# A change to a kernel

A Trainium2 kernel in raw Bass. Each change is traced through the code before it is run; then its result is given, and at the end why.

## The inputs

From the reference program:

~~~python
kernel_name = 'mk_early_fusion_d1_tok_img768_r4_623f56'
~~~

The reference program's inputs, by name, type and shape:

~~~text
x: float32 [32, 3, 112, 112]
txt: float32 [32, 32, 192]
L0_tok_pl_w: float32 [192, 3, 16, 16]
L0_tok_pl_b: float32 [192]
L0_tok_pl_dw: float32 [192, 1, 3, 3]
L0_tok_pl_pw: float32 [192, 192, 1, 1]
L0_tok_pl_pwb: float32 [192]
L0_tok_pg_w1: float32 [192, 768, 1, 1]
L0_tok_pg_b1: float32 [192]
L0_tok_pg_dw: float32 [192, 1, 3, 3]
L0_tok_pg_pw: float32 [192, 192, 1, 1]
L0_tok_pg_pwb: float32 [192]
L0_tok_pg_w2: float32 [192, 192, 1, 1]
L0_tok_pg_b2: float32 [192]
L0_tok_alpha: float32 [1, 192, 1, 1]
L0_tok_f1_dw: float32 [192, 1, 3, 3]
L0_tok_f1_pw: float32 [192, 192, 1, 1]
L0_tok_f1_pwb: float32 [192]
L0_tok_f2_dw: float32 [192, 1, 3, 3]
L0_tok_f2_pw: float32 [192, 192, 1, 1]
L0_tok_f2_pwb: float32 [192]
L0_tok_f3_dw: float32 [192, 1, 3, 3]
L0_tok_f3_pw: float32 [192, 192, 1, 1]
L0_tok_f3_pwb: float32 [192]
L0_tok_ln_g: float32 [192]
L0_tok_ln_b: float32 [192]
L0_tok_cls: float32 [1, 1, 192]
L0_attn_w_norm1: float32 [192]
L0_attn_W_in: float32 [384, 192]
L0_attn_W_gate: float32 [384, 192]
L0_attn_W_xproj: float32 [128, 384]
L0_attn_W_dt: float32 [384, 96]
L0_attn_b_dt: float32 [384]
L0_attn_A_log: float32 [384, 16]
L0_attn_D_skip: float32 [384]
L0_attn_W_out: float32 [192, 384]
L0_attn_w_ffn_norm: float32 [192]
L0_attn_W_up: float32 [512, 192]
L0_attn_W_gate_ffn: float32 [512, 192]
L0_attn_W_down: float32 [192, 512]
L0_ffn_ln1_g: float32 [192]
L0_ffn_ln1_b: float32 [192]
L0_ffn_in_proj_w: float32 [576, 192]
L0_ffn_in_proj_b: float32 [576]
L0_ffn_out_proj_w: float32 [192, 192]
L0_ffn_out_proj_b: float32 [192]
L0_ffn_ln2_g: float32 [192]
L0_ffn_ln2_b: float32 [192]
L0_ffn_router_w: float32 [8, 192]
L0_ffn_router_b: float32 [8]
L0_ffn_w1: float32 [8, 192, 768]
L0_ffn_b1: float32 [8, 768]
L0_ffn_w2: float32 [8, 768, 192]
L0_ffn_b2: float32 [8, 192]
~~~

## The kernel

This version passes the check below. Parts that the changes do not touch are left out, as marked.

~~~python
import itertools
from contextlib import ExitStack
import numpy as np
import concourse.bass as bass
from concourse import mybir
F32 = mybir.dt.float32
BF16 = mybir.dt.bfloat16
I32 = mybir.dt.int32
ALU = mybir.AluOpType
ACT = mybir.ActivationFunctionType
AX = mybir.AxisListType
B = 32
D = 192
HD = D // 2
# ... lines 15 to 17 left out
S = 1 + PATCHES + TXT
# ... lines 19 to 22 left out
class Own:
    def __init__(self, eng, sem, base=0):
        self.eng, self.sem, self.base, self.n = eng, sem, base, 0
# ... lines 26 to 29 left out
    def need(self, n):
        self.eng.wait_ge(self.sem, self.base + n)
class Stage:
    pass
def stack(base, *tensors):
    at = {}
    for name, size in tensors:
        at[name] = base
        base += -(-size // 32) * 32
    return at, base
# ... lines 40 to 63 left out
V_N = 129
CH = 4
IM = B // CH
NP = IM * PATCHES
# ... lines 68 to 78 left out
def tokenizer(nc, ctx, at, ps, H, vec, ident, eye, xcol, w_pl, w_pg, had, pw_mix, w96, vecs, pwb_row, lng_row, lnb_row, cls_row, txt):
    if True:
        def sb(name, shape, dt=F32):
            return nc.alloc_sbuf_tensor_at(name, shape, dt, offset=at[name])
        sems = []
        def sem(name):
            sems.append(ctx.enter_context(nc.semaphore(name)))
            return sems[-1]
# ... lines 87 to 98 left out
        L2 = sb("L2", [HD, 2, CH, NP])
# ... lines 100 to 104 left out
        TWO, PAIRS = ROW * GRID + PATCHES, IM // 2
        T0 = P1[0:TWO].rearrange("p k n -> p (k n)")[:, 0:CH * PAIRS * D].rearrange("p (b c) -> p b c", b=CH * PAIRS)
        rows = sb("rows", [TWO, 3, D])
# ... lines 108 to 144 left out
        def dw(eng, own, src, dst, tiles, c, col, done, given=None, read=None, tap=tap, parts=TAP_PARTS):
            part = src.shape[0]
            for k in tiles:
                if given is not None:
                    eng.wait_ge(*given(k))
                for t in range(9):
                    if t == 8 and read is not None:
                        eng.wait_ge(*read(k))
                    w = vec[0:part, col + 9 * k + t:col + 9 * k + t + 1]
                    for a, b in parts:
                        cols = slice(a * GRID, b * GRID)
                        acc = flat(psF[0:part, cols])
# ... lines 157 to 160 left out
                        else:
                            i = eng.scalar_tensor_tensor(flat(dst[:, k, cols]) if t == 8 else acc, tap(src, k, c, t, a, b), w, acc,
# ... lines 163 to 165 left out
            eng.sem_inc(done, 1)
# ... lines 167 to 195 left out
        def tensor(pe, tail):
# ... lines 197 to 233 left out
            for w in range(WAVES):
# ... lines 235 to 279 left out
                if w == WAVES - 2:
                    pe.wait_ge(s_r1, CH)
                    tail("first gates")
# ... lines 283 to 298 left out
        def scalar(act, tail):
# ... lines 300 to 303 left out
            for k, row in enumerate((pwb_row, lng_row, lnb_row)):
                act.dma_start(rows[:, k, :], row.rearrange("(a c) -> a c", a=1).broadcast_to([TWO, D])).then_inc(s_rows, 16)
# ... lines 306 to 347 left out
            for w in range(WAVES):
# ... lines 349 to 363 left out
                if w < CH:
# ... lines 365 to 368 left out
                    for k in range(2):
                        act.activation(L2[:, k, w, :], psA[0:HD, k, 0:NP], ACT.Identity,
# ... lines 371 to 403 left out
                if w == WAVES - 2:
                    tail("first gates")
                if w == CH - 2:
                    diagonals()
        def vector(v, tail):
# ... lines 409 to 416 left out
            def take_rows(c):
                for n in range(c * FILLS, (c + 1) * FILLS):
                    v.wait_ge(s_f[2], n + 1)
                    v.tensor_tensor(T0[:, 2 * n:2 * n + 2, :], f3_bank[n % 2].rearrange("p (j c) -> p j c", j=2),
                                    rows[:, 0:1, :].broadcast_to([TWO, 2, D]), ALU.add).then_inc(s_t0, 1)
# ... lines 422 to 428 left out
                for b in range(c * PAIRS, (c + 1) * PAIRS):
                    i = own.did(v.scalar_tensor_tensor(T0[:, b, :], T0[:, b, :], mv[:, b, 0:1], rows[:, 1, :], ALU.subtract, ALU.mult))
                own.need(i)
            def norm_rows(c):
                v.wait_ge(s_rs, c + 1)
                for b in range(c * PAIRS, (c + 1) * PAIRS):
                    i = v.scalar_tensor_tensor(T0[:, b, :], T0[:, b, :], rs[:, b:b + 1], rows[:, 2, :], ALU.mult, ALU.add)
# ... lines 436 to 473 left out
            tail("last rows")
            norm_rows(CH - 1)
        def gpsimd(g, tail):
            own = Own(g, s_ownp)
            def roots(c):
                g.wait_ge(s_mv, (c + 1) * PAIRS)
                a = slice(c * PAIRS, (c + 1) * PAIRS)
# ... lines 481 to 498 left out
            for w in range(WAVES):
# ... lines 500 to 514 left out
                if 0 <= w - 2 < CH:
                    c = w - 2
                    g.wait_ge(s_r2, c + 1)
                    for k in range(2):
                        i = g.tensor_tensor(by_images(PF[2], k, c), L2[:, k, c, :].rearrange("p (r i c) -> p r i c", i=IM, r=GRID),
# ... lines 520 to 528 left out
G = 4
N = G * S
ROUNDS = B // G
INNER = 384
NI = INNER // 128
STATE = 16
FFN = 512
NF = FFN // 128
EXPERTS = 8
TILES = B * S * 2 // 128 + EXPERTS - 1
RW = 208
CAP = -(-B * S // 128) * 128
BUCKET_ROWS = EXPERTS * CAP + 8 * 128
def at_least(eng, sem, value):
    if not isinstance(value, int) or value > 0:
        eng.wait_ge(sem, value)
HEADS = 12
DH = 16
DFF = 768
KF = DFF // 128
# ... lines 549 to 551 left out
def attention_front(nc, ctx, at, ps, H, vec, ident, w_qk, w_v, w_ao, w_r, rows_c, cst):
    def sb(name, shape, dt=F32):
        return nc.alloc_sbuf_tensor_at(name, shape, dt, offset=at[name])
    def sem(name):
        return ctx.enter_context(nc.semaphore(name))
# ... lines 557 to 560 left out
    kB = sb("kB", [128, 2, 3, G, 4, S]); V = sb("V", [S, 2, G, HEADS, DH + 1]); XS = sb("XS", [S, 2, G, RW]); inc = sb("c_inc", [S, EXPERTS, G + 1])
# ... lines 562 to 568 left out
    def loads(sp):
        for dst, src in ((wqk, w_qk), (wv, w_v), (wao, w_ao), (wr, w_r), (cs, cst)):
            sp.dma_start(dst[:], src).then_inc(s_w, 16)
        sp.dma_start(bro[:], rows_c.rearrange("(a n) -> a n", a=1).broadcast_to([S, 2 * D + EXPERTS])).then_inc(s_w, 16)
# ... lines 573 to 604 left out
    def project(pe, name, m_, done):
        for k in range(2):
            mm = pe.matmul(ps[:, BANKS[name], 0:N], wqk[:, k, m_, :], x2T[:, k, :], start=k == 0, stop=k == 1)
        mm.then_inc(done, 1)
# ... lines 609 to 628 left out
    def keep_keys(act, j, par, m_, place):
        act.wait_ge(s_k, j * 3 + (m_ + 1))
        for h in range(4):
            c = slice(32 * h, 32 * h + 32)
# ... lines 633 to 652 left out
def mamba(nc, ctx, block, at, ps, tok, fr, H, vec, ident, w_zg, w_x, w_dt, a_log, w_o, w_ug, w_dn, bc_d, xs):
    if True:
        def sb(name, shape, dt=F32):
            return nc.alloc_sbuf_tensor_at(name, shape, dt, offset=at[name])
        def sem(name):
            return ctx.enter_context(nc.semaphore(name))
        mv = sb("b_mv", [S, B, 2]); root = sb("b_root", [S, 2, B]); nb = sb("b_nb", [S, 2, B]); negm = sb("b_negm", [S, B])
        st = sb("b_st", [S, IM, 6]); r1, r12, nb1, nb12 = root[:, 0, :], root[:, 1, :], nb[:, 0, :], nb[:, 1, :]
        wzg = sb("wzg", [128, 3, INNER]); wx = sb("wx", [128, NI, 128]); wdt = sb("wdt", [HD, INNER])
        wo = sb("wo", [128, NI, D]); wug = sb("wug", [128, 3, FFN]); wdn = sb("wdn", [128, NF, D])
        A = sb("A", [128, NI, STATE])
        zero = sb("b_zero", [128, RW])
        s_w = sem("b_w"); s_wA = sem("b_wA"); s_wo = sem("b_wo"); s_wug = sem("b_wug"); s_cst = sem("b_cst"); s_zero = sem("b_zs"); s_zf = sem("b_zf")
# ... lines 666 to 671 stand in the diff
        sg = sb("sg", [128, 2, N]); z = sb("z", [128, 2, NI * N]); dtin = sb("dtin", [HD, N])
# ... lines 673 to 679 stand in the diff
        ss = sb("b_ss", [S, G]); ms = sb("b_ms", [S, G]); rr = sb("b_rr", [S, G])
        SIDE, SIDE0, BANK_A, BANK_S, BANK_Y = 2, 6, 0, 2, 4
        HALF = NI * N // 2
        s_A = sem("b_A"); s_A2 = sem("b_A2"); s_r1 = sem("b_r1s")
        s_hn = sem("b_hn"); s_tr = sem("b_tr"); s_hT = sem("b_hT"); s_gt = sem("b_gt"); s_zi = sem("b_zi")
        s_sg = sem("b_sg"); s_z = sem("b_z"); s_xp = sem("b_xp"); s_dtin = sem("b_dtin")
# ... lines 686 to 692 stand in the diff
        hs = ps[:, BANK_S:BANK_S + 2, :].rearrange("p a b -> p (a b)")[:, 0:NI * N]
        PIECES = ((0, 0, 0, N), (0, 1, N, HALF), (1, 1, HALF, 2 * N), (1, 2, 2 * N, 3 * N))
        def f2(t):
            return t.rearrange("p a b -> p (a b)")
        SIDE_TILES = [("O0", 0, s_x1, 2, 1), ("O1", 0, s_x1, 2, 2), ("RT0", 1, s_hT, 2, 1), ("RT1", 1, s_hT, 2, 2),
                      ("RG0", 1, s_z, 3, 1), ("RI0", 1, s_z, 3, 1), ("RG1", 1, s_z, 3, 2), ("RI1", 1, s_z, 3, 2),
                      ("RG2", 1, s_z, 3, 3), ("RI2", 1, s_z, 3, 3), ("X", 1, s_dtin, 1, 1),
                      ("PT0", 0, s_hfT, 2, 1), ("PT1", 0, s_hfT, 2, 2), ("D0", 1, s_xd, 3, 1), ("D1", 1, s_xd, 3, 2),
                      ("D2", 1, s_xd, 3, 3), ("G0", 0, s_av, 4, 1), ("U0", 0, s_av, 4, 1),
                      ("G1", 0, s_av, 4, 2), ("U1", 0, s_av, 4, 2), ("G2", 0, s_av, 4, 3), ("U2", 0, s_av, 4, 3),
# ... lines 703 to 707 left out
        WIDE.update(N0=BANK_Y, N1=BANK_Y + 1)
# ... lines 709 to 712 left out
        def program(engine, scan_first, step, pre, post, ending, side_first=False, done=(), late=lambda: None):
# ... lines 714 to 722 left out
            for s in range(STATE):
                if s not in done:
# ... lines 725 to 728 left out
            late()
# ... lines 730 to 735 left out
                turn(last, 1, s, True, True, False)
            ending(last)
        @block.sync
        def _(sp):
            def tail(point):
                if point == "stages over":
                    for dst, src in ((wzg, w_zg), (wx, w_x), (wdt, w_dt)):
                        sp.dma_start(dst[:], src).then_inc(s_w, 16)
                if point == "last sums":
# ... lines 745 to 750 stand in the diff
                sp.wait_ge(s_BCs, j + 1)
                if j >= 2:
                    sp.wait_ge(s_bx, (j - 1) * STATE)
# ... lines 754 to 763 stand in the diff
                    sp.wait_ge(s_zero, 1)
# ... lines 765 to 777 stand in the diff
            def free(name, mine, other):
                n = PLACE[name]
                side = SIDE_TILES[n][1]
                for back in range(1, len(SIDE_TILES) // SIDE + 1):
                    k = n - SIDE * back
                    _, kind, s_free, per, at = SIDE_TILES[k]
                    index = mine if kind == side else other
                    if index is None:
                        continue
                    if k < 0:
# ... lines 788 to 791 left out
            def turn(src, names, done, mine, other):
                for k in range(2):
# ... lines 794 to 796 left out
                    mm.then_inc(done, 1)
            def pair(banks, w, x, m, done):
                c_ = slice(m * 128, (m + 1) * 128)
                for k in range(2):
                    pe.matmul(ps[:, banks[k], 0:N], w[:, k, c_], x[:, 0, :], start=True, stop=False)
                for k in range(2):
                    half = slice(64 * k, 64 * k + 64)
                    pe.matmul(ps[:, banks[k], 0:N], w[half, 2, c_], x[half, 1, :], start=False, stop=True).then_inc(done[k], 1)
            def step_size(name, m, j, other):
                free(name, j, other)
                pe.matmul(ps[:, bank(name), 0:N], wdt[:, m * 128:(m + 1) * 128], dtin[:], start=True, stop=True).then_inc(s_dtp, 1)
            def pre(j, par, s, other):
                if s == 2:
                    pe.wait_ge(s_hn, j + 1)
                    turn(hn, ("RT0", "RT1"), s_tr, j, other)
                if s in (3, 4, 5):
# ... lines 813 to 817 left out
                    pair((bank(f"RG{m}"), bank(f"RI{m}")), wzg, hT, m, (s_gt, s_zi))
                if s == 6:
                    pe.wait_ge(s_z, j * 3 + 3)
                    free("X", j, other)
                    for k in range(NI):
                        mm = pe.matmul(ps[:, bank("X"), 0:N], wx[:, k, :], z[:, par, k * N:(k + 1) * N],
                                       start=k == 0, stop=k == NI - 1)
# ... lines 825 to 831 left out
            def post(p, par, s, other):
                if s == 1:
                    pe.wait_ge(s_xl, (p + 1) * G)
                    for h in range(2):
                        free(f"O{h}", p, other)
                        pe.matmul(ps[0:S, bank(f"O{h}"), 0:2 * D], ident[0:S, 0:S], xl[:, par, 2 * h:2 * h + 2, :], start=True, stop=False)
                        if h == 0:
                            pe.wait_ge(s_y, p + 1)
                        for q in range(2):
                            c = (2 * h + q) * S
                            for k in range(NI):
                                mm = pe.matmul(ps[0:S, bank(f"O{h}"), q * D:(q + 1) * D], y[:, k * N + c:k * N + c + S], wo[:, k, :],
                                               start=False, stop=q == 1 and k == NI - 1)
# ... lines 845 to 864 left out
                            free(f"N{h}", p, other)
                        pe.matmul(ps[0:S, wide(f"N{h}", p), 0:2 * D], ident[0:S, 0:S], x1[:, 2 * h:2 * h + 2, :], start=True, stop=False)
                        for q in range(2):
                            c = (2 * h + q) * S
                            for k in range(NF):
                                mm = pe.matmul(ps[0:S, wide(f"N{h}", p), q * D:(q + 1) * D], av[:, k, c:c + S], wdn[:, k, :],
                                               start=False, stop=q == 1 and k == NF - 1)
                        mm.then_inc(s_dn, 1)
            def first():
                pe.wait_ge(tok.s_t0, CH * IM // 4)
# ... lines 875 to 888 stand in the diff
                mm.then_inc(s_ys, 1)
            def step(i, par, s, last):
                add_y(i, par, s)
            def late():
                pe.wait_ge(s_wo, 32)
                pe.wait_ge(s_wug, 16)
            EARLY = (2, 3, 4)
            def tail(point):
                for s in {"first gates": (2, 3), "second gates": (4,)}[point]:
                    pre(0, 0, s, None)
# ... lines 899 to 921 left out
            program(pe, first, step, pre, post, ending, side_first=True, done=EARLY, late=late)
        @block.scalar
        def _(act):
            def keep_turned(dst, names, v_, done, kept, j):
                high = slice(64, 128)
                act.wait_ge(done, j * 2 + 1)
                act.activation(dst[:, 0, :], ps[:, bank(names[0]), 0:N], ACT.Identity, bias=0.0, scale=vec[:, v_:v_ + 1]).then_inc(kept, 1)
                act.wait_ge(done, j * 2 + 2)
                for rows in (high, slice(0, 64)):
                    a = act.activation(dst[rows, 1, :], ps[high, bank(names[1]), 0:N], ACT.Identity, bias=0.0, scale=vec[high, v_ + 1:v_ + 2])
# ... lines 932 to 935 left out
            def softplus_in(j, m):
                act.wait_ge(s_dtp, j * 3 + (m + 1))
                act.activation(rl[:, m, :], ps[:, bank(f"D{m}"), 0:N], ACT.Relu, bias=vec[:, V_B_DT + m:V_B_DT + m + 1])
                act.activation(ax[:, m, :], ps[:, bank(f"D{m}"), 0:N], ACT.Abs, bias=vec[:, V_B_DT + m:V_B_DT + m + 1]).then_inc(s_xd, 1)
            def logarithm(j):
                act.wait_ge(s_u, j + 1)
                act.activation(f2(lnw[:]), f2(u[:]), ACT.Ln, bias=1.0).then_inc(s_c1, 1)
            def pre(j, par, s, other):
                if s == 1:
                    if isinstance(j, int) and j == 0:
                        act.wait_ge(s_r1, 1)
                    for q in range(G):
                        h_, b = rows_of(j, q)
                        a = act.activation(hn[:, q, :], h_, ACT.Identity, bias=nb12[:, b], scale=r12[:, b])
                    a.then_inc(s_hn, 1)
                if s == 2:
                    keep_turned(hT, ("RT0", "RT1"), V_H_NORM, s_tr, s_hT, j)
                if s in (3, 4, 5):
# ... lines 954 to 957 left out
                    act.activation(sg[:, m % 2, :], ps[:, bank(f"RG{m}"), 0:N], ACT.Tanh, scale=0.5).then_inc(s_sg, 1)
                if s == 6:
                    act.wait_ge(s_xp, j + 1)
                    at_least(act, s_bd, j * 16)
                    act.activation(BCs[:], ps[96:96 + 2 * STATE, bank("X"), 0:N], ACT.Copy).then_inc(s_BCs, 1)
                    act.activation(dtin[:], ps[0:HD, bank("X"), 0:N], ACT.Copy).then_inc(s_dtin, 1)
# ... lines 964 to 966 left out
                if s == 9:
                    softplus_in(j, 2)
                    act.wait_ge(s_xd, j * 3 + 3)
                    act.activation(f2(u[:]), f2(ax[:]), ACT.Exp, scale=-1.0).then_inc(s_u, 1)
# ... lines 971 to 1008 left out
            def decays(i, par, t):
                for h, parts in ((0, ((0, 0, G, 0), (1, 0, G // 2, N))), (1, ((1, G // 2, G, 0), (2, 0, G, N // 2)))):
                    at_least(act, s_scan, 2 * (i * STATE + t) + (h - 1))
# ... lines 1012 to 1018 left out
                    a.then_inc(s_ab, 1)
            def first():
# ... lines 1021 to 1029 left out
            def drain(p):
                act.wait_ge(s_ys, p * STATE + STATE)
                act.activation(y[:].rearrange("p (a n) -> p a n", a=2), ps[:, BANK_Y:BANK_Y + 2, 0:HALF], ACT.Copy).then_inc(s_y, 1)
            def step(i, par, s, last):
# ... lines 1034 to 1037 left out
                if s == 3 and isinstance(i, int) and i == 0:
                    act.wait_ge(s_bx, 1)
                    for m in range(NI):
                        a = act.activation(skip[:, m, :], ident[:], ACT.Copy, scale=vec[:, V_DSKIP + m:V_DSKIP + m + 1])
                    a.then_inc(s_skip, 1)
            def late():
                act.wait_ge(s_r1, CH)
            def tail(point):
                for s in {"first gates": (1, 2, 3), "second gates": (4,)}[point]:
# ... lines 1047 to 1068 left out
            program(act, first, step, pre, post, ending, side_first=True, done=(1, 2, 3, 4), late=late)
        @block.vector
        def _(v):
# ... lines 1072 to 1074 left out
            def chunk_stats(c):
                a = slice(c * IM, (c + 1) * IM)
# ... lines 1077 to 1088 left out
            def pre(j, par, s, other):
                if s in (3, 4, 5):
# ... lines 1091 to 1093 left out
                    v.scalar_tensor_tensor(z[:, par, m * N:(m + 1) * N], sg[:, m % 2, :], 1.0, ps[:, bank(f"RI{m}"), 0:N],
                                           ALU.add, ALU.mult).then_inc(s_z, 1)
                if s == 10 and isinstance(j, int) and j == 0:
                    v.wait_ge(s_u, 1)
                    v.tensor_scalar(f2(ax[:]), f2(u[:]), 1.0, -1.0, ALU.add, ALU.add).then_inc(s_w1, 1)
                    v.wait_ge(s_w1, 1)
                    v.tensor_tensor(f2(ax[:]), f2(u[:]), f2(ax[:]), ALU.subtract).then_inc(s_sp, 1)
                    v.wait_ge(s_sp, 1)
                    v.tensor_tensor(f2(ax[:]), f2(ax[:]), f2(rl[:]), ALU.add).then_inc(s_sp, 1)
# ... lines 1103 to 1105 left out
                    v.tensor_tensor(f2(dt[:, par]), f2(ax[:]), f2(lnw[:]), ALU.add).then_inc(s_dt, 1)
                    v.wait_ge(s_dt, 1)
                    v.tensor_tensor(f2(dtz[:, par]), f2(dt[:, par]), z[:, par, :], ALU.mult).then_inc(s_dtz, 1)
            def post(p, par, s, other):
                if s in (10, 11, 12, 13):
                    m = s - 10
                    v.wait_ge(s_th, p * 4 + (m + 1))
                    v.scalar_tensor_tensor(th[:, m % 2, :], th[:, m % 2, :], 1.0, ps[:, wide(f"G{m}", p), 0:N], ALU.add, ALU.mult).then_inc(s_tv, 1)
                    v.wait_ge(s_tv, p * 4 + (m + 1))
                    v.wait_ge(s_up, p * 4 + (m + 1))
                    v.scalar_tensor_tensor(av[:, m, :], th[:, m % 2, :], 0.5, ps[:, wide(f"U{m}", p), 0:N], ALU.mult, ALU.mult).then_inc(s_av, 1)
            def scan(i, t):
                for h in range(2):
# ... lines 1119 to 1125 stand in the diff
            def first():
                v.sem_inc(s_left, 1)
                scan(0, 0)
# ... lines 1129 to 1137 stand in the diff
                if point == "last but one taps":
                    v.wait_ge(tok.s_cls, 32)
                    chunk_stats(0)
                    v.wait_ge(s_w, 48)
                    v.tensor_scalar(wzg[:, 1, :], wzg[:, 1, :], 0.5, None, ALU.mult)
                    v.tensor_scalar(wzg[64:128, 2, :], wzg[64:128, 2, :], 0.5, None, ALU.mult).then_inc(s_cst, 1)
                if point == "last wave":
                    v.wait_ge(tok.s_lr, CH - 1)
                    pre(0, 0, 3, None)
                if point == "last taps":
                    pre(0, 0, 4, None)
                if point == "last rows":
# ... lines 1150 to 1176 left out
            program(v, first, step, pre, post, ending, done=(3, 4, 5, 6))
        @block.gpsimd
        def _(g):
            def chunk_roots(c):
                a = slice(c * IM, (c + 1) * IM)
# ... lines 1182 to 1184 left out
                g.tensor_tensor(nb[:, :, a], root[:, :, a], negm[:, a].rearrange("p (a b) -> p a b", a=1).broadcast_to([S, 2, IM]),
                                ALU.mult).then_inc(s_r1, 1)
            def pre(j, par, s, other):
                if s in (10, 11) and isinstance(j, int) and j == 0:
                    return
                if s == 10:
                    g.tensor_scalar(f2(ax[:]), f2(u[:]), 1.0, -1.0, ALU.add, ALU.add).then_inc(s_w1, 1)
                    g.wait_ge(s_w1, j + 1)
                    g.tensor_tensor(f2(ax[:]), f2(u[:]), f2(ax[:]), ALU.subtract).then_inc(s_sp, 1)
                    g.wait_ge(s_sp, j * 2 + 1)
                    g.tensor_tensor(f2(ax[:]), f2(ax[:]), f2(rl[:]), ALU.add).then_inc(s_sp, 1)
                if s == 11:
                    g.wait_ge(s_c1, j + 1)
                    g.wait_ge(s_sp, j * 2 + 2)
                    g.tensor_tensor(f2(dt[:, par]), f2(ax[:]), f2(lnw[:]), ALU.add).then_inc(s_dt, 1)
                    g.wait_ge(s_dt, j + 1)
                    g.tensor_tensor(f2(dtz[:, par]), f2(dt[:, par]), z[:, par, :], ALU.mult).then_inc(s_dtz, 1)
            def post(p, par, s, other):
                if s == 4:
                    g.wait_ge(s_ms, p + 1)
                    g.tensor_tensor(rr[:], ms[:], nh[:, 0, 0:G], ALU.pow).then_inc(s_rr, 1)
                if s == 6:
                    g.wait_ge(s_hf, p + 1)
                    for k in range(2):
                        n = g.tensor_tensor(x1[:, 2 * k:2 * k + 2, :], x1[:, 2 * k:2 * k + 2, :],
                                            H[:, bass.ds(p * G + 2 * k, 2), :], ALU.add)
# ... lines 1211 to 1217 stand in the diff
                p = (par + t // STATE) % 2
                g.tensor_tensor(Bx[:, t % RING], dtz[:, p],
                                BC[:, t % STATE // GROUP, 0, t % GROUP, :].rearrange("p (a n) -> p a n", a=1).broadcast_to([128, NI, N]),
                                ALU.mult).then_inc(s_bx, 1)
            def first():
                g.wait_ge(tok.s_tapped, CH)
                g.wait_ge(tok.s_dwf[2], CH)
                g.sem_inc(s_left, 1)
                for t in range(AHEAD):
# ... lines 1227 to 1229 left out
                    g.wait_ge(s_u, i + 2)
                if not last or s + AHEAD < STATE:
                    inputs(i, par, s + AHEAD)
            def tail(point):
                chunk_roots(0)
            g.memset(nh[:], -0.5).then_inc(s_nh, 1)
            g.wait_ge(s_nh, 1)
            tok.gpsimd(g, tail)
            for c in range(1, CH):
# ... lines 1239 to 1244 stand in the diff
                post(last, 1, 4, None)
                post(last, 1, 6, None)
                fr.roots(g, 1)
                fr.roots(g, 2)
            program(g, first, step, pre, post, ending)
        left = Stage()
        left.s_H, left.s_add = s_H, s_add
        return left
K_NORM, K_PICK, K_RANK, K_GATES, K_PLACE = 8, 7, 13, 6, 4
FIRST = 12
HANDED = 7
FULL_ROUNDS = 4
assert (FULL_ROUNDS * G * S * 2 - EXPERTS * 127) // 128 >= FIRST
def attention(nc, ctx, block, at, ps, fr, left, H, out, xs, W1, W2, te, to, ident, vec, w1d, w2d, b1d, b2d):
    if True:
        def sb(name, shape, dt=F32):
            return nc.alloc_sbuf_tensor_at(name, shape, dt, offset=at[name])
        def sem(name):
            return ctx.enter_context(nc.semaphore(name))
# ... lines 1264 to 1280 left out
        le_rest = sb("c_le2", [1, TILES + 1 - FIRST, EXPERTS]); XS_more = [sb("XS3", [S, G, RW]), sb("XS2", [S, G, RW])]
# ... lines 1282 to 1295 left out
        ex = experts(nc, ctx, at, ps, out, W1, W2, te, to, ident, vec, xs, s_s, s_tab, s_b2)
# ... lines 1297 to 1326 left out
        def _(sp):
# ... lines 1328 to 1338 left out
            sp.dma_start(ex.b2[:], b2d.rearrange("(a e) d -> a e d", a=1).broadcast_to([128, EXPERTS, D])).then_inc(s_b2, 16)
# ... lines 1340 to 1352 left out
            for done in s_late:
                sp.wait_ge(done, 16 * 2 * G)
# ... lines 1355 to 1358 left out
        def _(pe):
# ... lines 1360 to 1371 left out
            def turn(src, names, done, i):
                for k in range(2):
# ... lines 1374 to 1377 left out
                    mm.then_inc(done, 1)
            def project(name, m_, done, j):
# ... lines 1380 to 1382 left out
                mm.then_inc(done, 1)
# ... lines 1384 to 1424 left out
            def step(i, par, q):
                g = i * G + q
                if behind(i, q, 0):
# ... lines 1428 to 1430 left out
                    at_least(pe, s_E, g)
# ... lines 1432 to 1439 left out
                if behind(i, q, 2):
# ... lines 1441 to 1446 left out
                    at_least(pe, s_x3, i * G + (q - 3))
# ... lines 1448 to 1566 left out
        def _(v):
# ... lines 1568 to 1573 left out
            def step(i, par, q):
                if behind(i, q, 0):
# ... lines 1576 to 1579 left out
                    at_least(v, s_pt, i * G + (q - 1))
                    for a in range(2):
                        n = v.tensor_tensor(E[:, q % 2, 6 * a:6 * a + 6, :], sc[:, a],
                                            mx[:, q % 2, 6 * a:6 * a + 6].rearrange("p (h a) -> p h a", a=1).broadcast_to([S, 6, S]),
                                            ALU.subtract)
                    n.then_inc(s_E, 1)
                if behind(i, q, 2):
# ... lines 1587 to 1591 left out
                    v.tensor_tensor(ao[:, c % 2], o[:, :, 0:DH], rc[:, c % 2].rearrange("p (h a) -> p h a", a=1).broadcast_to([S, HEADS, DH]),
# ... lines 1593 to 1605 left out
                if behind(i, q, 3):
# ... lines 1607 to 1609 left out
                    if c == 0:
                        at_least(v, s_add, r - 1)
# ... lines 1612 to 1634 left out
            def norm(p, par, q):
                if q == 3:
# ... lines 1637 to 1647 left out
                    assert n == K_NORM, n
            ie = iota_e.rearrange("p (a e) -> p a e", a=1).broadcast_to(W)
            def col(a):
                return a.rearrange("p (b a) -> p b a", a=1).broadcast_to(W)
# ... lines 1652 to 1662 left out
            def pick(p):
# ... lines 1664 to 1667 left out
                v.tensor_tensor(L[:], ps[0:S, bank("LG"), 0:G * EXPERTS].rearrange("p (b e) -> p b e", b=G),
                                bro[:, 2 * D:].rearrange("p (a e) -> p a e", a=1).broadcast_to(W), ALU.add).then_inc(s_L, 1)
# ... lines 1670 to 1678 left out
                assert own.n == K_PICK, own.n
            def rank(p):
# ... lines 1681 to 1693 left out
                assert own.n == K_RANK - K_GATES, own.n
            def gates(p):
# ... lines 1696 to 1705 left out
                assert own.n == K_GATES, own.n
            def offsets(p):
# ... lines 1708 to 1710 left out
                v.tensor_tensor(sl[:], ps[0:S, bank("PX"), 0:G * EXPERTS].rearrange("p (e q) -> p q e", q=G),
                                first_row.rearrange("p (a e) -> p a e", a=1).broadcast_to(W), ALU.add).then_inc(s_sl, 1)
            def place(p):
# ... lines 1714 to 1721 left out
                assert n == K_PLACE, n
# ... lines 1723 to 1730 left out
            def which_experts(first, number, le):
                TW = [1, number, EXPERTS]
                do(v.tensor_tensor(le[:], ct[:].rearrange("p (a e) -> p a e", a=1).broadcast_to(TW),
                                   iota_t[0:1, 0:number].rearrange("p (t a) -> p t a", a=1).broadcast_to(TW), ALU.is_le))
                do(v.tensor_reduce(tf[:, 0:number], le[:], AX.X, ALU.add))
                own.did(v.tensor_scalar(te[:, first:first + number], tf[:, 0:number], float(EXPERTS - 1), None, ALU.min))
                do(v.tensor_tensor(le[:], le[:], hop[:].rearrange("p (a e) -> p a e", a=1).broadcast_to(TW), ALU.mult))
            def which_rows(first, number, le, starts):
# ... lines 1739 to 1742 left out
                do(v.tensor_copy(to[:, first:first + number], tf[:, 0:number]))
# ... lines 1744 to 1798 left out
        def _(g):
            g.wait_ge(s_w, 16 * 6)
            g.wait_ge(s_r1, 3)
            def scatter(p, c, ks=(0, 1)):
                for k in ks:
                    g.indirect_dma_start(out=xs, out_offset=bass.IndirectOffsetOnAxis(ap=slot[:, p % 2, k, c:c + 1], axis=0),
# ... lines 1805 to 1857 left out
            t.done()
def experts(nc, ctx, at, ps, out, W1, W2, te, to, ident, vec, xs, s_s, s_tab, s_b2):
    if True:
        def sb(name, shape, dt=F32):
            return nc.alloc_sbuf_tensor_at(name, shape, dt, offset=at[name])
        def sem(name):
            return ctx.enter_context(nc.semaphore(name))
        xg = sb("xg", [128, 2, RW]); xT = sb("xT", [128, 2, 2, 128]); b1 = sb("e_b1", [128, KF, EXPERTS]); wh = sb("wh", [128, 4, DFF // 2]); hb = sb("hb", [128, 2, DFF])
        hT = sb("hT_", [128, 2, KF, 128]); yb = sb("yb", [128, 2, D]); yt = sb("yt", [128, 4, D]); b2 = sb("b2", [128, EXPERTS, D])
# ... lines 1867 to 1870 left out
        s_ht = sem("e_ht"); s_hT = sem("e_hT"); s_y = sem("e_y"); s_yb = sem("e_yb"); s_yt = sem("e_yt"); s_add = sem("e_add")
# ... lines 1872 to 1875 left out
        def rest_of(engine, step, first):
            for j in range(first, FIRST + 4):
# ... lines 1878 to 1887 left out
        def loads(sp):
            t = Stage()
            def load(j, p):
                row = sp.value_load(to[0:1, bass.ds(j, 1)] if not isinstance(j, int) else to[0:1, j:j + 1],
                                    min_val=0, max_val=BUCKET_ROWS - 128)
                sp.dma_start(xg[:, p, :], xs[bass.ds(row, 128), :]).then_inc(s_xg[p], 16)
# ... lines 1894 to 1905 left out
        def tensor(pe):
# ... lines 1907 to 1910 left out
            def turn(j, p):
                pe.wait_ge(s_xg[p], per_slot(j, p))
                if not isinstance(j, int) or j >= 3:
                    at_least(pe, s_xT, j)
# ... lines 1915 to 1917 left out
            def up(j, p4, e):
# ... lines 1919 to 1921 left out
                at_least(pe, s_ge, j)
# ... lines 1923 to 1925 left out
                for h in range(2):
                    half = slice(64 * h, 64 * h + 64)
# ... lines 1928 to 1930 left out
            def flip(j, p):
                pe.wait_ge(s_ge, j + 1)
                at_least(pe, s_hT, j)
# ... lines 1934 to 1936 left out
            def down(j, p, e, between):
                pe.wait_ge(s_hT, j + 1)
                at_least(pe, s_yb, j)
                for k in range(KF):
                    if k == 1:
                        between()
                    mm = pe.matmul(ps[:, Y, 0:D], hT[:, p, k, :], W2[:, k, bass.ds(e, 1), :].rearrange("p a n -> p (a n)"),
                                   start=k == 0, stop=k == KF - 1)
                mm.then_inc(s_y, 1)
# ... lines 1946 to 1963 left out
        def scalar(act):
            t = Stage()
            def affine(j, p):
                act.wait_ge(s_tx, j + 1)
                high = slice(64, 128)
                act.activation(xT[:, p, 0, :], ps[:, turned(j), 0:128], ACT.Identity, bias=vec[:, V_E_B:V_E_B + 1], scale=vec[:, V_E_G:V_E_G + 1])
                for rows in (high, slice(0, 64)):
                    a = act.activation(xT[rows, p, 1, :], ps[high, turned(j), 128:256], ACT.Identity,
# ... lines 1972 to 1979 left out
            def hidden(j, p):
# ... lines 1981 to 1987 left out
                for k in range(KF):
                    a = act.activation(hT[:, p, k, :], ps[:, FLIPPED + k // 3, (k % 3) * 128:(k % 3 + 1) * 128], ACT.Gelu,
# ... lines 1990 to 2002 left out
        def vector(v):
# ... lines 2004 to 2014 left out
            def affine(j, p):
                v.wait_ge(s_tx, j + 1)
                high = slice(64, 128)
                v.tensor_scalar(xT[:, p, 0, :], ps[:, turned(j), 0:128], vec[:, V_E_G:V_E_G + 1], vec[:, V_E_B:V_E_B + 1], ALU.mult, ALU.add)
                for rows in (high, slice(0, 64)):
                    a = v.tensor_scalar(xT[rows, p, 1, :], ps[high, turned(j), 128:256], vec[high, V_E_G + 1:V_E_G + 2],
                                        vec[high, V_E_B + 1:V_E_B + 2], ALU.mult, ALU.add)
                a.then_inc(s_xT, 1)
            def step(j, p4):
# ... lines 2024 to 2036 left out
                if is_tile(j - 1):
                    n = (p4 + 3) % 4
                    v.wait_ge(s_y, j)
# ... lines 2040 to 2051 left out
        def gpsimd(g):
# ... lines 2053 to 2060 left out
            def done():
# ... lines 2062 to 2065 left out
            t.add, t.done, t.high_rows = add, done, high_rows
# ... lines 2067 to 2076 left out
def _two_thirds(a):
    import numpy as np
    a = np.asarray(a).reshape(192)
    return np.stack([a[0:128], np.concatenate([a[128:192], a[128:192]])], axis=1)
def _paired(first, second):
    import numpy as np
    first, second = np.asarray(first).T, np.asarray(second).T
    return np.stack([first[0:128], second[0:128], np.concatenate([first[128:192], second[128:192]])], axis=1)
def _mixed(loc, g):
    import numpy as np
    loc, g = np.asarray(loc).reshape(192, -1), np.asarray(g).reshape(192, -1)
    return np.stack([loc[0:128], np.concatenate([loc[128:192], g[128:192]]), g[0:128]], axis=1)
# ... lines 2089 to 2104 left out
def _layout(x):
# ... lines 2106 to 2114 left out
    a["w96"] = np.stack([t[n].reshape(192, 192).T.reshape(2, 96, 192)
# ... lines 2116 to 2126 left out
    a["cls_row"] = np.broadcast_to(t["tok_cls"].reshape(1, 192), (32, 192))
    a["txt"] = t["txt"]
    rows = lambda w, p: w.T.reshape(-1, p, w.shape[0]).transpose(1, 0, 2)
    a["w_zg"] = _paired(t["attn_W_gate"], t["attn_W_in"])
    wx = t["attn_W_xproj"]
    a["w_x"] = rows(wx, 128)
    a["w_dt"] = t["attn_W_dt"].T
    a["a_log"] = t["attn_A_log"].reshape(3, 128, 16).transpose(1, 0, 2)
    a["w_o"] = rows(t["attn_W_out"], 128)
    a["w_ug"] = _paired(t["attn_W_gate_ffn"], t["attn_W_up"])
    a["w_dn"] = rows(t["attn_W_down"], 128)
    a["eye"] = np.eye(128, dtype=f32)
    wq, wk, wv = t["ffn_in_proj_w"].reshape(3, 192, 192)
    a["w_qk"] = rows(np.concatenate([_heads(wq), _heads(wk)]), 96).reshape(96, 2, 6, 128)
    a["w_v"], a["w_ao"], a["w_r"] = rows(wv, 96), rows(t["ffn_out_proj_w"], 96), rows(t["ffn_router_w"], 96)
# ... lines 2142 to 2148 left out
    before = np.triu(np.ones((s, s), f32), 1)
    keep = np.ones((8, 5), f32)
    keep[:, 0] = 0
    wide = lambda v: np.broadcast_to(v.reshape(1, -1), (s, v.size))
    token = 128 + np.arange(32)[None, :] * s + np.arange(s)[:, None]
    a["cst"] = np.concatenate([before, np.ones((s, s), f32), wide(np.arange(8, dtype=f32)), wide(np.arange(8, dtype=f32) * CAP),
                               wide(keep), token.astype(f32), wide(np.arange(49, dtype=f32))], axis=1)
    return {k: np.ascontiguousarray(v) for k, v in a.items()}
def places(base):
    F, NS = 4, 3 * N * 4
    shared, base = stack(-(-base // 32) * 32, ("vec", V_N * F), ("b_id", 128 * F), ("te", (TILES + 1) * F),
                         ("to", (TILES + 1) * F))
    pad, half = PADN * F, NP * 2 * F
    dense = 2 * IM * ROW * GRID * F
    early, over = stack(base, ("wp", 6 * D * F), ("hd", 2 * PIX * F), ("wc", KT * 2 * D * F), ("pwm", 3 * D * F), ("xc", 2 * KT * NP * F),
                        ("D1", 3 * NP * F), ("LS", half), ("G2", half), ("TG", half), ("PF0", 2 * pad), ("PF1", 2 * pad))
# ... lines 2165 to 2177 stand in the diff
    rest, top = stack(late["prod"], ("dt", 2 * NS), ("dtz", 2 * NS), ("xl", 2 * G * D * F))
    assert top <= late["DF0"]
    states, top = stack(top, ("hc", 4 * NS))
    assert top <= late["rows"]
    post, top = stack(top, ("y", NS), ("x1", G * D * F), ("hf", G * D * F), ("hfT", 2 * N * F), ("th", 2 * N * F), ("av", NF * N * F),
                      ("wug", 4 * FFN * F), ("b_zero", RW * F), ("b_ss", G * F), ("b_ms", G * F), ("b_rr", G * F))
    assert top <= end
    stats, _ = stack(end, ("b_st", IM * 6 * F), ("b_mv", B * 2 * F), ("b_root", 2 * B * F), ("b_nb", 2 * B * F), ("b_negm", B * F),
                     ("b_nh", 2 * IM * F))
    small = G * F
    table = G * EXPERTS * F
    front, top = stack(base, ("wqk", 12 * 128 * F), ("wv", 2 * D * F), ("wao", 2 * D * F), ("wr", 2 * EXPERTS * F),
                       ("bro", (2 * D + EXPERTS) * F), ("c_cst", (2 * S + 2 * EXPERTS + EXPERTS * (G + 1) + B + TILES + 1) * F), ("qb", 3 * F),
                       ("c_turned", G * D * F), ("x2T", 2 * N * F), ("qT", 2 * NS), ("V", 2 * G * HEADS * (DH + 1) * F),
                       ("c_mv", 2 * B * F), ("c_root", 2 * B * F), ("c_stats", 6 * B * F), ("c_nh", 2 * B * F))
    assert top <= first["BC"]
    routing, top = stack(top, ("c_x", 2 * D * F), ("ao", 2 * D * F), ("aoT", 4 * S * F), ("XN", 2 * G * D * F),
                         *((name, table) for name in ("c_L", "c_eq", "c_t", "c_l2", "c_sel0", "c_sel1", "c_gt0", "c_gt1", "c_sl")),
                         *((name, small) for name in ("c_ms", "c_rr", "c_m0", "c_m1", "c_it", "c_d", "c_e2", "c_gs0", "c_gs1")),
                         ("c_st", G * 6 * F), ("c_mg", G * 2 * F), ("c_sf", 2 * G * F), ("c_slot", 4 * G * F), ("c_ni", EXPERTS * F),
                         ("c_nt", EXPERTS * F), ("c_ct", EXPERTS * F), ("c_hop", EXPERTS * F), ("c_tf", (TILES + 1) * F),
# ... lines 2199 to 2205 stand in the diff
                       ("tail", 4 * (EXPERTS + 1) * F), ("dest", 4 * F))
    assert top <= heads["kB"] + 12 * N * F
    tiles2, top = stack(heads["kB"] + 12 * N * F, ("hb", 2 * DFF * F), ("hT_", 2 * KF * 128 * F), ("XS2", G * RW * F))
    assert top <= heads["XS"]
    table_, top = stack(front["wqk"], ("XS3", G * RW * F), ("c_le2", (TILES + 1 - FIRST) * EXPERTS * F))
    assert top <= front["wv"]
    table1, top = stack(front["c_stats"], ("c_le1", FIRST * EXPERTS * F), ("c_fl", EXPERTS * F), ("c_t1", EXPERTS * F))
    assert top <= front["c_nh"]
    at = {}
    for part in (shared, early, late, first, scan, more, rest, states, post, stats, front, routing, heads, heads2, w_experts, tiles, tiles2, table_, table1):
        at.update(part)
    return at
def program(nc, io):
    xs = nc.dram_tensor("buckets", (BUCKET_ROWS, RW), F32, kind="Internal").ap()
    bc_d = nc.dram_tensor("bc_rows", (2, 2 * STATE, N), F32, kind="Internal").ap()
    with nc.sbuf_tensor("H", [S, B, D], F32) as H:
        with ExitStack() as ctx, ExitStack() as tok_ctx:
# ... lines 2223 to 2230 left out
            left = mamba(nc, ctx, block, at, ps, tok, fr, H, vec, ident, io["w_zg"], io["w_x"], io["w_dt"], io["a_log"], io["w_o"],
                         io["w_ug"], io["w_dn"], bc_d, xs)
# ... lines 2233 to 2237 left out
            attention(nc, ctx, block, at, ps, fr, left, H, io["out"], xs, W1, W2, te, to, ident, vec, io["w1d"], io["w2d"], io["b1d"], io["b2d"])
# ... lines 2239 to 2249 left out
~~~

## The check

Each version is built for the chip and then run in the instruction-level simulator with its race detector on. The run must end, and the outputs must be finite and agree with the reference within bounds. A version can fail by a data race, a semaphore race, a deadlock, NaN or inf, wrong values, a read of memory that it has not written, or a refusal by the build. The simulator fills memory that was never written with NaN and refuses most reads of bytes that still belong to an earlier tile.

## Change 1, to the kernel above

~~~diff
--- before.py
+++ after.py
@@ -666,6 +666,8 @@
         s_own = sem("b_own"); s_left = sem("b_left"); s_var = sem("b_var"); s_root = sem("b_roots"); s_nh = sem("b_nhs"); nh = sb("b_nh", [S, 2, IM])
         RING = 4
         GROUP = 4
+        PARTS = (1, 1, 2, 2)
+        SKIP = 9
         LONG = 4
         AHEAD = 3
         xl = sb("xl", [S, 2, G, D]); hn = sb("hn", [S, G, D]); hT = sb("hT", [128, 2, N])
@@ -673,7 +675,7 @@
         BCs = sb("BCs", [2 * STATE, N])
         rl = sb("rl", [128, NI, N]); ax = sb("ax", [128, NI, N]); u = sb("u", [128, NI, N]); lnw = sb("lnw", [128, NI, N])
         dt = sb("dt", [128, 2, NI, N]); dtz = sb("dtz", [128, 2, NI, N])
-        BC = sb("BC", [128, STATE // GROUP, 2, GROUP, N]); Bx = sb("Bx", [128, RING, NI, N])
+        BC = sb("BC", [128, STATE // GROUP, 2, GROUP, N]); CL = sb("CL", [128, GROUP, N]); Bx = sb("Bx", [128, RING, NI, N])
         hc = sb("hc", [128, LONG, NI, N]); skip = sb("skip", [128, NI, 128])
         y = sb("y", [128, NI * N]); x1 = sb("x1", [S, G, D]); hf = sb("hf", [S, G, D]); hfT = sb("hfT", [128, 2, N])
         th = sb("th", [128, 2, N]); av = sb("av", [128, NF, N])
@@ -686,7 +688,7 @@
         s_BCs = sem("b_BCs"); s_bd = sem("b_bd"); s_BC = [sem(f"b_BC{g}") for g in range(STATE // GROUP)]
         s_dtp = sem("b_dtp"); s_xd = sem("b_xd"); s_u = sem("b_u")
         s_w1 = sem("b_w1"); s_c1 = sem("b_c1"); s_sp = sem("b_sp"); s_dt = sem("b_dt"); s_dtz = sem("b_dtz")
-        s_ab = sem("b_ab"); s_bx = sem("b_bx"); s_scan = sem("b_scan"); s_hc = sem("b_hc"); s_ys = sem("b_ys"); s_skip = sem("b_skip"); s_y = sem("b_y")
+        s_ab = sem("b_ab"); s_bx = sem("b_bx"); s_scan = sem("b_scan"); s_hc = sem("b_hc"); s_hm = sem("b_hm"); s_ys = sem("b_ys"); s_skip = sem("b_skip"); s_y = sem("b_y")
         s_o = sem("b_o"); s_x1 = sem("b_x1"); s_sq = sem("b_sqs"); s_ms = sem("b_mss"); s_rr = sem("b_rr2"); s_hf = sem("b_hf"); s_tr2 = sem("b_tr2")
         s_hfT = sem("b_hfT"); s_g = sem("b_g"); s_up = sem("b_up"); s_th = sem("b_th"); s_tv = sem("b_tv"); s_av = sem("b_av"); s_dn = sem("b_dn")
         s_H = sem("b_H"); s_xl = sem("b_xl"); s_add = sem("b_add")
@@ -745,6 +747,10 @@
                     sp.dma_start(A[:], a_log).then_inc(s_wA, 16)
                     for dst, src in ((wo, w_o), (wdn, w_dn)):
                         sp.dma_start(dst[:], src).then_inc(s_wo, 16)
+            def fill(j):
+                part = BUCKET_ROWS // ROUNDS
+                sp.dma_start(xs[j * part:(j + 1) * part, :].rearrange("(n p) c -> p n c", p=128),
+                             zero[:].rearrange("p (a c) -> p a c", a=1).broadcast_to([128, part // 128, RW])).then_inc(s_zf, 16)
             tok.sync(sp, tail)
             for j in range(ROUNDS):
                 par = j % 2
@@ -754,10 +760,31 @@
                 sp.dma_start(bc_d[par], BCs[:]).then_inc(s_bd, 16)
                 sp.wait_ge(s_bd, 16 * (j + 1))
                 rows = bc_d[par].rearrange("(a k g s) n -> a g k s n", a=1, k=2, s=GROUP)
-                for g in range(STATE // GROUP):
-                    if j >= 1:
-                        sp.wait_ge(s_hc, (j - 1) * STATE + (g + 1) * GROUP)
-                    sp.dma_start(BC[:, g], rows[:, g].broadcast_to([128, 2, GROUP, N])).then_inc(s_BC[g], 16)
+                def spread(g, k=slice(0, 2)):
+                    dst = BC[:, g, k]
+                    if k == slice(1, 2) and g == 3 and par == 1:
+                        dst = CL[:].rearrange("p (k s) n -> p k s n", k=1)
+                    sp.dma_start(dst, rows[:, g, k].broadcast_to([128, k.stop - k.start, GROUP, N])).then_inc(s_BC[g], 16)
+                old = (j - 1) * STATE
+                if j >= 1:
+                    sp.wait_ge(s_hc, old + 4)
+                spread(0)
+                if j >= 2:
+                    sp.wait_ge(s_hc, old)
+                spread(3, slice(1, 2))
+                if j >= 1:
+                    fill(j)
+                    sp.wait_ge(s_hc, old + 8)
+                spread(1)
+                if j >= 1:
+                    sp.wait_ge(s_bx, old + 12)
+                spread(2, slice(0, 1))
+                if j >= 1:
+                    sp.wait_ge(s_bx, old + 16)
+                spread(3, slice(0, 1))
+                if j >= 1:
+                    sp.wait_ge(s_hc, old + 12)
+                spread(2, slice(1, 2))
                 if j == 0:
                     sp.wait_ge(tok.s_out[CH - 1], 32)
                     sp.dma_start(wug[:], w_ug).then_inc(s_wug, 16)
@@ -765,13 +792,11 @@
                     sp.wait_ge(s_left, 4)
                     for s_ in tok.sems:
                         sp.sem_clear(s_)
-                part = BUCKET_ROWS // ROUNDS
-                sp.dma_start(xs[j * part:(j + 1) * part, :].rearrange("(n p) c -> p n c", p=128),
-                             zero[:].rearrange("p (a c) -> p a c", a=1).broadcast_to([128, part // 128, RW])).then_inc(s_zf, 16)
+                    fill(0)
             sp.wait_ge(s_dt, ROUNDS)
             fr.loads(sp)
             for g in range(STATE // GROUP):
-                sp.wait_ge(s_BC[g], 16 * ROUNDS)
+                sp.wait_ge(s_BC[g], 16 * PARTS[g] * ROUNDS)
             sp.wait_ge(s_zf, 16 * ROUNDS)
         @block.tensor
         def _(pe):
@@ -875,14 +900,14 @@
                 pe.sem_inc(s_left, 1)
                 pe.wait_ge(s_cst, 2)
             def add_y(i, par, s):
-                pe.wait_ge(s_hc, i * STATE + (s + 1))
-                if s == 0:
-                    at_least(pe, s_y, i)
-                if s == STATE - 1:
+                if s == SKIP:
                     if isinstance(i, int) and i == 0:
                         pe.wait_ge(s_skip, 1)
                     for h, m, a, b in PIECES:
                         pe.matmul(ps[:, BANK_Y + h, a - h * HALF:b - h * HALF], skip[:, m, :], z[:, par, a:b], start=False, stop=False)
+                pe.wait_ge(s_hc, i * STATE + (s + 1))
+                if s == 0:
+                    at_least(pe, s_y, i)
                 for h in range(2):
                     mm = pe.matmul(ps[:, BANK_Y + h, 0:HALF], ident[:], f2(hc[:, s % LONG])[:, h * HALF:(h + 1) * HALF],
                                    start=s == 0, stop=s == STATE - 1)
@@ -1119,7 +1144,7 @@
                     v.wait_ge(s_ab, 2 * (i * STATE + t) + (h + 1))
                     if h == 0:
                         v.wait_ge(s_bx, i * STATE + (t + 1))
-                        at_least(v, s_hc, i * STATE + t)
+                    at_least(v, s_hc if h else s_hm, i * STATE + t)
                     c = slice(h * HALF, (h + 1) * HALF)
                     v.tensor_tensor_scan(hs[:, c], ps[:, BANK_A + h, 0:HALF], f2(Bx[:, t % RING])[:, c],
                                          0.0, ALU.mult, ALU.add).then_inc(s_scan, 1)
@@ -1129,9 +1154,10 @@
             def step(i, par, s, last):
                 v.wait_ge(s_scan, 2 * (i * STATE + s) + 2)
                 at_least(v, s_ys, i * STATE + (s - LONG + 1))
-                v.tensor_tensor(hc[:, s % LONG], hs.rearrange("p (a n) -> p a n", a=NI),
-                                BC[:, s // GROUP, 1, s % GROUP, :].rearrange("p (a n) -> p a n", a=1).broadcast_to([128, NI, N]),
-                                ALU.mult).then_inc(s_hc, 1)
+                C = CL[:, s % GROUP, :] if par == 1 and s // GROUP == 3 else BC[:, s // GROUP, 1, s % GROUP, :]
+                for a, b, done in ((0, 2, s_hm), (2, 3, s_hc)):
+                    v.tensor_tensor(hc[:, s % LONG, a:b], hs.rearrange("p (a n) -> p a n", a=NI)[:, a:b],
+                                    C.rearrange("p (a n) -> p a n", a=1).broadcast_to([128, b - a, N]), ALU.mult).then_inc(done, 1)
                 if not last or s + 1 < STATE:
                     scan(i, s + 1)
             def tail(point):
@@ -1211,7 +1237,7 @@
                     n.then_inc(s_add, 1)
             def inputs(i, par, t):
                 if t % GROUP == 0:
-                    g.wait_ge(s_BC[t % STATE // GROUP], (i + t // STATE + 1) * 16)
+                    g.wait_ge(s_BC[t % STATE // GROUP], (i + t // STATE + 1) * 16 * PARTS[t % STATE // GROUP])
                 at_least(g, s_scan, 2 * (i * STATE + (t - RING + 1)))
                 if t % STATE == 0:
                     g.wait_ge(s_dtz, i + t // STATE + 1)
@@ -1239,6 +1265,7 @@
                 chunk_roots(c)
             g.memset(zero[:], 0.0).then_inc(s_zero, 1)
             def ending(last):
+                g.wait_ge(s_ys, (ROUNDS - 1) * STATE + SKIP + 1)
                 g.wait_ge(s_bx, ROUNDS * STATE)
                 fr.fills(g, lambda: g.wait_ge(s_hc, ROUNDS * STATE))
                 fr.roots(g, 0)
@@ -2165,13 +2192,13 @@
     late, end = stack(over, ("PF2", 2 * pad), ("L2", CH * half), ("R2", half), ("prod", PRODUCTS * NP * F), ("DF0", dense),
                       ("DF1", dense), ("DF2", dense), ("wf", 8 * D * F), ("rows", 3 * D * F), ("gate", 8 * F), ("st", IM * 6 * F),
                       ("mv", B * 2 * F), ("ve", B * F), ("rs", B * F), ("nh", B * F), ("P1", 3 * pad))
-    first, top = stack(base, ("rl", NS), ("ax", NS), ("u", NS), ("lnw", NS), ("hn", G * D * F), ("hT", 2 * N * F), ("sg", 2 * N * F), ("skip", NI * 128 * F),
-                       ("dtin", N * F), ("BCs", N * F), ("room", N * F + 4096), ("wzg", 4 * INNER * F), ("wx", NI * 128 * F + 544), ("wdt", INNER * F),
+    first, top = stack(base, ("rl", NS), ("ax", NS), ("u", NS), ("lnw", NS), ("hn", G * D * F), ("hT", 2 * N * F), ("sg", 2 * N * F),
+                       ("dtin", N * F), ("BCs", N * F), ("skip", NI * 128 * F), ("wzg", 4 * INNER * F), ("wx", NI * 128 * F + 544), ("wdt", INNER * F),
                        ("BC", 2 * STATE * N * F))
     first["diag"] = -(-first["dtin"] // 64) * 64
     assert early["xc"] <= first["diag"] and first["diag"] + 9 * HD * F <= first["wzg"] and first["wzg"] <= early["D1"]
     assert top <= late["L2"] and first["BC"] < early["PF0"]
-    scan, top = stack(top, ("Bx", 4 * NS))
+    scan, top = stack(top, ("Bx", 4 * NS), ("CL", 4 * N * F))
     assert top <= late["L2"]
     more, top = stack(late["L2"], ("z", 2 * NS), ("A", NI * STATE * F), ("wo", NI * D * F), ("wdn", NF * D * F))
     assert top <= late["prod"]
@@ -2199,7 +2226,7 @@
                          ("mx", 2 * HEADS * F), ("rc", 2 * HEADS * F), ("Mx", EXPERTS * (G + 1) * F))
     top = max(top, first["BC"])
     heads, top = stack(top, ("c_inc", EXPERTS * (G + 1) * F), ("kB", 24 * N * F), ("XS", 2 * G * RW * F))
-    assert top <= scan["Bx"]
+    assert top <= late["L2"]
     heads2, top = stack(top, ("E", 2 * HEADS * S * F), ("PT", 2 * HEADS * S * F))
     w_experts, end = stack(top, ("W1", EXPERTS * W1_ROW * F), ("wh", 2 * DFF * F), ("W2", KF * EXPERTS * D * F))
     tiles, top = stack(heads["kB"], ("xg", 2 * RW * F), ("xT", 4 * 128 * F), ("e_b1", KF * EXPERTS * F), ("yb", 2 * D * F), ("yt", 4 * D * F), ("b2", EXPERTS * D * F),
~~~

### Trace

1. The diff, in order.
 - `PARTS = (1, 1, 2, 2)` and `SKIP = 9` are added.
 - `CL` [128, 4, N] and the semaphore `s_hm` are added.
 - The sync queue splits each refill of `BC` into `spread(g, k)` pieces and moves the `xs` fill.
 - The final waits become `16 * PARTS[g] * ROUNDS`.
 - `add_y` issues the skip matmuls at s = 9, before its `s_hc` wait.
 - `scan` waits on `s_hm` for h = 0 and on `s_hc` for h = 1.
 - The vector multiply into `hc` is split into slices 0:2 (`s_hm`) and 2:3 (`s_hc`).
 - `inputs` waits for `(i + t // STATE + 1) * 16 * PARTS[...]`.
 - gpsimd's `ending` gains a wait on `s_ys`.
 - `places` drops `room`, moves `skip`, adds `CL`, and loosens one assert to `late["L2"]`.

2. Shapes. With S = 82, TILES + 1 matches the 49 table entries in `cst`; this gives N = 328, so NS = 3936 bytes. HALF is 492 columns and `hs` is 984 columns across banks 2 and 3.

3. Do the split multiply and the scans protect `hs`? Scan h = 0 writes columns 0:492. Slice 0:2 reads 0:656 and signals `s_hm`, so that half is covered. Scan h = 1 writes 492:984. Its readers are slice 0:2, already awaited, and slice 2:3, awaited through `s_hc`. For the first trip, t = 0 of round 0 needs value 0. PE waits on `s_hc`, raised by the later vector instruction. The Trainium skill describes ScalarE and VectorE queues as strict FIFO, so the earlier slice is finished too. The operands keep their memories, and the output [128, b-a, N] matches the broadcast.

4. Do the skip matmuls at s = 9 hit a live accumulation? s = 0 opened banks 4 and 5 with `start=s == 0`. Steps 1 to 8 added, and s = 15 closes. The skip matmuls use start=False, so they add. `z[:, par]` belongs to this round, and `pre` writes the other parity. In round 0, `s_skip` comes from act's step 3 behind `s_bx` >= 1, which is no cycle.

5. Space. Take offsets from `base`.
 - `dtin` 24064, `BCs` 25376, `skip` 26688, `wzg` 28224, `wx` 34368, `wdt` 39520, `BC` 41056, `Bx` 83040, `CL` 98784 to 104032.
 - The old top was 104192, so the new top is 160 bytes lower and the `late["L2"]` assert holds as before.
 - `diag` needs 3456 bytes plus rounding, against 4160 before `wzg`.
 - `early["xc"] <= first["diag"]` depends on PIX and KT, which are left out.

6. Who overwrites the moved buffers at the end? `V` spans 25664 to 32192 and now covers `skip`. gpsimd's new wait is (ROUNDS - 1) * 16 + 10, which is exactly the `s_ys` count after the s = 9 `add_y` of the last round. The skip reads precede it. The direct loads of `fr.loads` end near 12064, inside `rl`..`lnw`, as before. `XS` ends near 85000 and now touches `Bx`. It already lay over group 3 of `BC`, and the callback waits for `s_hc` = 128, which follows the last scan. The bodies of `fills` are left out.

7. Are the refills safe as data? For round j, old = 16(j-1).
 - `spread(0)` waits for hc old+4.
 - `spread(1)` waits for hc old+8.
 - 2B waits for bx old+12, 3B for bx old+16, and 2C for hc old+12. Each follows its last reader.
 - 3C alternates between `BC[:, 3, 1]` and `CL`. For j >= 2 it waits for hc old, which covers the readers of round j-2.
 - In round 1, `CL` is first written after `s_left` >= 4. The vector reads it for par = 1 and s = 12..15.
 - `bc_d[par]` is rewritten after bx (j-1)*16, which implies that every piece of round j-2 was awaited.

8. Deadlock? 3B of round j needs bx old+16. Bx index 15 of round j-1 needs scan index 11 of that round, already fed. 2C then needs hc old+12. gpsimd needs both pieces of group 2 only at t = 8 of round j. No cycle appears.

9. Now the shared counts. Group 2: round j+1's first piece is 2B, behind `s_bx` >= 16j+12. Bx indices 8..11 of round j come after gpsimd's wait `s_BC[2]` >= 32(j+1). Every increment of round j has therefore landed before another starts, so that count is unambiguous.

10. Group 3: is the same true? The order in a round is 3C, then 3B. gpsimd waits at t = 12 of round i for `s_BC[3]` >= 32(i+1). The intended increments are 3C and 3B of rounds 0..i. The next increment is 3C of round i+1. Before issuing it, sync has waited for:
 - `s_BCs` >= i+2;
 - `s_bx` >= 16i (for i >= 1);
 - `s_bd`;
 - `s_hc` >= 16i+4 for `spread(0)`;
 - `s_hc` >= 16i, when i+1 >= 2.

11. Does any of these imply that 3B of round i has landed? For i = 0, hc 4 needs Bx 0..3, hence only `s_BC[0]`. The production of `BCs` at pre s = 6 hangs on `s_xp`, `s_z` and hc up to about 16i+7, hence groups 0 and 1. gpsimd first waits for group 3 when it prepares t = 12, at step 9. Nothing on the sync queue waits for `s_BC[3]` before the end. `s_left` is raised before gpsimd's inputs begin.

12. Numbers for i = 0: 3C of round 0 gives 16. The wait needs 32. 3B of round 0 gives 16, and 3C of round 1, issued after hc 4, gives another 16. Either can bring the count to 32. For i = 3 the wait is 128 and the base is 96 + 16, with the same pair of candidates. For i = 7 no later piece exists.

13. Does the common queue order them? The Trainium skill's DMA page says that completion is not FIFO per issuing engine, and that two DMAs in flight sharing one semaphore can satisfy a wait early. The removed code held the group 3 refill until hc (j-1)*16+16, after gpsimd had met the previous count. That ordering has gone. A premature pass would also let gpsimd read `BC[:, 3, 0]` beside its DMA, but the ambiguous count comes first.

14. Weighing. The split multiply, the skip matmuls, the layout, `CL` and group 2 all close. The remaining fault is the group 3 count, which 3B of one round and 3C of the next can both meet, in rounds 0 to 6. In simulated time 3B probably lands long before, so values would likely be right, and the outcome rests on the detector not crediting queue order. The forecast is a semaphore race on `s_BC[3]`.

Verdict before the run: it fails with a semaphore race (chance of passing: 36 in 100).

### Result

The version passed the check.

## Why change 1 passed

A near version failed with a data race:

~~~text
RaceCondition: Single-core race (core 0)
READ(skip_129) without proper synchronization with prior op WRITE(V_91) which is Pool instruction #292, but this READ is only synchronized with Pool instructions through #290.
Prior Instruction I-6100 :  PL Memset out=[dt.float32@V_91_set:[[1632, 82], [1, 1632]]] mode=Const constant=1065353216  update:S[c_cst]++1
Current Instruction I-1415 :  PE Matmult wait:S[b_hc]>=128 out=[dt.float32@ps_set+2048:[[4096, 128], [1, 328]]] in=[dt.float32@z_116_set+984:[[1968, 128], [1, 328]], dt.float32@skip_129_set:[[384, 128], [1, 128]]] start_tensor_calc=False stop_tensor_calc=False tile_size=(128, 128) tile_position=(0, 0) 
~~~

From that version to this one:

~~~diff
--- before.py
+++ after.py
@@ -668,4 +668,5 @@
         GROUP = 4
         PARTS = (1, 1, 2, 2)
+        SKIP = 9
         LONG = 4
         AHEAD = 3
@@ -900,12 +901,12 @@
                 pe.wait_ge(s_cst, 2)
             def add_y(i, par, s):
-                pe.wait_ge(s_hc, i * STATE + (s + 1))
-                if s == 0:
-                    at_least(pe, s_y, i)
-                if s == STATE - 1:
+                if s == SKIP:
                     if isinstance(i, int) and i == 0:
                         pe.wait_ge(s_skip, 1)
                     for h, m, a, b in PIECES:
                         pe.matmul(ps[:, BANK_Y + h, a - h * HALF:b - h * HALF], skip[:, m, :], z[:, par, a:b], start=False, stop=False)
+                pe.wait_ge(s_hc, i * STATE + (s + 1))
+                if s == 0:
+                    at_least(pe, s_y, i)
                 for h in range(2):
                     mm = pe.matmul(ps[:, BANK_Y + h, 0:HALF], ident[:], f2(hc[:, s % LONG])[:, h * HALF:(h + 1) * HALF],
@@ -1265,4 +1266,5 @@
             g.memset(zero[:], 0.0).then_inc(s_zero, 1)
             def ending(last):
+                g.wait_ge(s_ys, (ROUNDS - 1) * STATE + SKIP + 1)
                 g.wait_ge(s_bx, ROUNDS * STATE)
                 fr.fills(g, lambda: g.wait_ge(s_hc, ROUNDS * STATE))
~~~

The change moves `skip` from the slot after `sg` to the slot after `BCs`, bytes 26688 to 28224 from `base`. `V` covers 25664 to 32192. The old slot ended at 25600, so layout alone kept the two apart.

In the near version `add_y` read `skip` at `s == STATE - 1`, behind `s_hc` >= 128. Its gpsimd `ending` waited only for `s_bx` before `fr.fills`. The message pairs I-6100, the Pool Memset of `V`, with I-1415, the PE Matmult reading `skip_129`. Nothing ordered them.

This version reads `skip` at `s == SKIP` and adds `g.wait_ge(s_ys, (ROUNDS - 1) * STATE + SKIP + 1)`, which is 112 + 10 = 122. That increment sits on the last matmul of step 9, issued after the skip matmuls. The skill's TensorE page has matmuls complete in program order, so the reads are over.

The other tight place is `s_BC[3]`. After piece 3B of round i, sync issues `sp.dma_start(bc_d[par], BCs[:])` and waits for its full count before 3C of round i+1. By the skill's DMA page, 32 and 128 partitions both give k = 16, and each engine's semaphore write lands after all its earlier writes. So 3B has landed. That the detector credits this is likely; the message does not say.

On a chip. No chip run of this version is shown, and a pass in the simulator leaves that open.

The trace in hindsight. Steps 11 to 13 went wrong. Step 10 rightly lists "`s_bd`" among the waits, but step 11 never tests it and claims that nothing implies 3B has landed. The printed lines `sp.dma_start(bc_d[par], BCs[:]).then_inc(s_bd, 16)` and `sp.wait_ge(s_bd, 16 * (j + 1))` stand between 3B of one round and 3C of the next. Counting engines would have shown it: `BCs` has 32 partitions and the spreads have 128, so all use the same 16.

Step 13 took the page's warning that completion is not FIFO, whose example is a later k = 1 DMA, as if it covered a later k = 16 one whose full count is waited for, here the `bc_d` store between 3B and 3C. It left out the strongly ordered write. Step 12's claim that either piece can bring the count to 32 is therefore false: 3B counts before 3C is issued.

Step 6 was right about `V`, `skip` and the value 122, though step 14 did not name that as the riskiest place. Step 5 gives offsets 3072 bytes too high from `wdt` on: `wx` takes `NI * 128 * F + 544` = 2080 bytes, so `wdt` is at 36448, `BC` at 37984, `Bx` at 79968 and `CL` at 95712 to 100960, and the old top was 101120. The difference of 160 bytes, and so the conclusion about the `late["L2"]` assert, still holds.

To carry over. When two DMAs share a semaphore, check every full-count wait between their issues, even on another DMA's semaphore, and compute k for each before calling the count ambiguous. When a buffer moves in a hand-made layout, check the next phase's first write to those bytes against its last reader.
